# A change to a kernel

A Trainium2 kernel in Tile for eight cores. Each change is traced through the code before it is run; then its result is given, and at the end why.

## The inputs

From the reference program:

~~~python
kernel_name = 'mk_hybrid_d1_jaxref_r8_db9910'
~~~

The reference program's inputs, by name, type and shape, before any split over the cores:

~~~text
L0_attn_a_x: bfloat16 [16, 256, 256]
L0_attn_a_Wq: bfloat16 [256, 256]
L0_attn_a_Wk: bfloat16 [256, 256]
L0_attn_a_Wv: bfloat16 [256, 256]
L0_attn_a_Wo: bfloat16 [256, 256]
L0_attn_b_Wq: bfloat16 [16, 256]
L0_attn_b_Wk: bfloat16 [16, 256]
L0_attn_b_Wog: bfloat16 [256, 256]
L0_attn_b_Wig: bfloat16 [256, 256]
L0_attn_b_g_weight: bfloat16 [256]
L0_ffn_gate_cp: bfloat16 [2033]
L0_ffn_up_cp: bfloat16 [2033]
L0_ffn_down_cp: bfloat16 [2033]
~~~

## The kernel

This version passes the check below.

~~~python
import numpy as np
import ml_dtypes
import concourse.bass as bass
from concourse import mybir
from concourse.expressions import smin
BF = mybir.dt.bfloat16
F32 = mybir.dt.float32
ACT = mybir.ActivationFunctionType
ALU = mybir.AluOpType
AX = mybir.AxisListType
N_CTRL = 2033
TAPS = 8
def input_shard_spec():
    return {"L0_attn_a_x": (("core_a", "core_b", "hbm"), None, None)}
def _basis():
    n = 1024 * 256
    t = np.linspace(0.0, N_CTRL - 1.0, n, dtype=np.float64)
    i = np.clip(np.floor(t).astype(np.int64), 0, N_CTRL - 2)
    f = (t - i).astype(np.float32).astype(np.float64)
    f2, f3 = f * f, f * f * f
    w = [0.5 * (-f + 2 * f2 - f3), 0.5 * (2 - 5 * f2 + 3 * f3), 0.5 * (f + 4 * f2 - 3 * f3), 0.5 * (f3 - f2)]
    rows = np.arange(n) // 256
    r, p = rows // 128, rows % 128
    base = 254 * r + 2 * p - 4
    base = np.where(p < 2, np.maximum(254 * r - 2, 0), base)
    base = np.where(p >= 126, np.minimum(254 * r + 249, N_CTRL - TAPS), base)
    out = np.zeros((n, TAPS))
    for k in range(4):
        c = np.clip(i + k - 1, 0, N_CTRL - 1) - base
        assert c.min() >= 0 and c.max() < TAPS
        np.add.at(out, (np.arange(n), c), w[k])
    return out.reshape(8, 128, 256, TAPS).transpose(0, 1, 3, 2).reshape(8 * 128, TAPS * 256)
def kernel(tc, ins, outs):
    nc = tc.nc
    groups = [list(range(8))]
    x = ins["L0_attn_a_x"]
    out = outs[0]
    npbf = ml_dtypes.bfloat16
    c_basis = nc.inline_tensor(_basis().astype(npbf), "c_basis")
    eye = np.eye(128)
    p_ = np.arange(128)[:, None]
    t_ = np.arange(256)[None, :]
    imp = (t_ == 32 * (p_ // 16)).astype(np.float32)
    ktok = (np.arange(16)[None, :] % 8 == 4 * (np.arange(16)[None, :] // 8) + p_ // 32).astype(np.float32)
    tri = (np.arange(128)[None, :] >= p_).astype(np.float32)
    amask = np.concatenate([tri, np.ones((128, 128)), tri], 1)
    c_f32 = nc.inline_tensor(np.concatenate([imp, eye, ktok, p_ % 32 == 16], 1).astype(np.float32), "c_f32")
    c_id = nc.inline_tensor(eye.astype(npbf), "c_id")
    c_bf = nc.inline_tensor(amask.astype(npbf), "c_bf")
    pid = nc.sync.partition_id()
    pid_pool = nc.gpsimd.partition_id()
    import contextlib
    with contextlib.ExitStack() as es:
        es.enter_context(tc.block(schedule_with_timeline_sim=True))
        cst = es.enter_context(tc.sbuf_pool(name="cst", bufs=1))
        wk = es.enter_context(tc.sbuf_pool(name="wk", bufs=1))
        pss = es.enter_context(tc.psum_pool(name="pss", bufs=1))
        psm = es.enter_context(tc.psum_pool(name="psm", bufs=2))
        def mm_tile(shape, dtype=F32):
            return psm.tile(shape, dtype, name="mm", tag="m0")
        xb = cst.tile([128, 4, 256], BF, name="xb")
        xv = x.rearrange("b (t p) f -> p (b t) f", p=128)
        idt = cst.tile([128, 128], BF, name="idt")
        cbf = cst.tile([128, 384], BF, name="cbf")
        cf = cst.tile([128, 401], F32, name="cf")
        idb = idt[:]
        amask_t = cbf[:]
        imp_t = cf[:, 0:256]
        idf = cf[:, 256:384]
        spare_t = cf[:, 400:401]
        ktok_t = cf[:, 384:400].rearrange("p (t c) -> p t c", t=2)
        wnat = {}
        def wload(eng, nm):
            t = cst.tile([128, 2, 256], BF, name="n_" + nm)
            eng.dma_start(out=t[:], in_=ins[nm].rearrange("(c p) f -> p c f", p=128))
            wnat[nm] = t
        cps = [ins[nm] for nm in ("L0_ffn_gate_cp", "L0_ffn_up_cp", "L0_ffn_down_cp")]
        cpw = cst.tile([128, 3, TAPS], BF, name="cpw")
        bas = cst.tile([128, TAPS, 256], BF, name="bas")
        def window(eng, m, p0, p1, off, step):
            eng.dma_start(out=cpw[p0:p1, m, :], in_=bass.AP(cps[m], off, [[step, p1 - p0], [1, TAPS]]))
        nc.sync.dma_start(out=xb[:, 0:2, :], in_=xv[:, 0:2, :])
        nc.scalar.dma_start(out=xb[:, 2:4, :], in_=xv[:, 2:4, :])
        nc.scalar.dma_start(out=idt[:], in_=c_id[:, :])
        for m in range(3):
            window(nc.sync, m, 2, 126, pid * 254, 2)
        wload(nc.scalar, "L0_attn_a_Wq")
        wload(nc.scalar, "L0_attn_a_Wk")
        for m in range(3):
            window(nc.sync, m, 0, 2, smin(pid, 1) * 252 + (pid - smin(pid, 1)) * 254, 0)
            window(nc.gpsimd, m, 126, 128, smin(pid_pool * 254 + 249, N_CTRL - TAPS), 0)
        nc.sync.dma_start(out=bas[:].rearrange("p c h -> p (c h)"), in_=c_basis[bass.ds(pid * 128, 128), :])
        wload(nc.scalar, "L0_attn_a_Wv")
        wload(nc.sync, "L0_attn_a_Wo")
        nc.sync.dma_start(out=cbf[:], in_=c_bf[:, :])
        wb = cst.tile([16, 2, 256], BF, name="wb")
        nc.sync.dma_start(out=wb[:, 0, :], in_=ins["L0_attn_b_Wq"][:, :])
        nc.sync.dma_start(out=wb[:, 1, :], in_=ins["L0_attn_b_Wk"][:, :])
        nc.sync.dma_start(out=cf[:], in_=c_f32[:, :])
        wload(nc.sync, "L0_attn_b_Wog")
        wload(nc.sync, "L0_attn_b_Wig")
        gw = cst.tile([128, 256], BF, name="gw")
        nc.sync.dma_start(out=gw[:], in_=ins["L0_attn_b_g_weight"][:].unsqueeze(0).to_broadcast([128, 256]))
        mhalf = cst.tile([128, 2], F32, name="mhalf")
        nc.vector.memset(mhalf[:], -0.5)
        quarter = cst.tile([128, 1], F32, name="quarter")
        nc.vector.memset(quarter[:], 0.25)
        warm = cst.tile([128, 256], BF, name="warm")
        nc.vector.memset(warm[:], 0.0)
        wqT = cst.tile([128, 2, 4, 4, 32], BF, name="wqT")
        wkT = cst.tile([128, 2, 4, 4, 32], BF, name="wkT")
        nc.vector.memset(wqT[:], 0.0)
        nc.vector.memset(wkT[:], 0.0)
        def warm_up():
            wp = pss.tile([128, 256], F32, name="sp", tag="s3")
            for _ in range(26):
                nc.tensor.matmul(wp[:], warm[:, 0:128], warm[:], start=True, stop=True)
        wT_t = {}
        def transpose_w(nm):
            ps = mm_tile([128, 2, 256], BF)
            for ic in range(2):
                for oc in range(2):
                    nc.tensor.transpose(ps[:, ic, oc * 128 : oc * 128 + 128], wnat[nm][:, oc, ic * 128 : ic * 128 + 128], idb)
            return ps
        def wT(nm):
            wT_t[nm] = cst.tile([128, 2, 256], BF, name="T_" + nm)
            ps = transpose_w(nm)
            yield 250
            nc.vector.tensor_copy(wT_t[nm][:], ps[:])
            yield 350
        def wT_heads(nm, dst):
            ps = transpose_w(nm)
            yield 250
            nc.vector.tensor_copy(
                dst[:].rearrange("p c g j d -> p c (g j) d")[:, :, :, 0:16],
                ps[:].rearrange("p c (h d) -> p c h d", d=16),
            )
        bT = cst.tile([128, 2, 2, 8, 16], BF, name="bT")
        def gla_weights():
            ps = mm_tile([128, 2, 2, 16], BF)
            for m in range(2):
                for ic in range(2):
                    nc.tensor.transpose(ps[:, m, ic, :], wb[:, m, ic * 128 : ic * 128 + 128], idt[0:16, 0:16])
            yield 250
            for m in range(2):
                nc.vector.tensor_copy(bT[:, m], ps[:, m].unsqueeze(2).to_broadcast([128, 2, 8, 16]))
        diag = cst.tile([128, TAPS, 3, 128], BF, name="diag")
        mine = cst.tile([128, 2, 3, 128], BF, name="mine")
        every = cst.tile([128, 8, 768], BF, name="every")
        ev = every[:].rearrange("p r (a m f) -> p r a m f", a=2, m=3)
        def spline():
            for c in range(0, TAPS, 2):
                nc.gpsimd.affine_select(
                    diag[:, c : c + 2], cpw[:, :, c : c + 2].rearrange("p m c -> p c m").unsqueeze(3).to_broadcast([128, 2, 3, 128]),
                    pattern=[[0, 2], [0, 3], [1, 128]], compare_op=ALU.is_equal, fill=0.0, base=0, channel_multiplier=-1,
                )
            yield 1200
            for hc in range(2):
                ps = mm_tile([128, 3, 128])
                for c in range(TAPS):
                    if c == TAPS // 2:
                        yield 1000
                    nc.tensor.matmul(
                        ps[:], bas[:, c, hc * 128 : hc * 128 + 128], diag[:, c],
                        start=(c == 0), stop=(c == TAPS - 1),
                    )
                nc.vector.tensor_copy(mine[:, hc, 0:2, :], ps[:, 0:2, :])
                nc.vector.tensor_copy(mine[:, hc, 2, :].rearrange("p (q h) -> p h q", q=4), ps[:, 2, :].rearrange("p (h q) -> p h q", q=4))
                yield 1000
            with tc.collective(replica_groups=groups, shared_outs=[every[:]], sems=1) as cc:
                (recv,) = cc.sems
                cc.remote_dma_broadcast_einops(
                    every[:], mine[:].rearrange("p a m f -> p (a m f)"), remote_sem=recv, repeat="R p f -> S p R f"
                )
                cc.wait_inc(recv, 16, acquire=[every[:]])
            open_exchange()
        class Seq:
            def __init__(self, s):
                self.s, self.n = s, 0
            def tile(self, shape, dtype, name):
                return wk.tile(shape, dtype, name=name + "AB"[self.s])
            def mm(self, shape, dtype=F32):
                return psm.tile(shape, dtype, name="mm", tag="m%d" % self.s)
        unit_n = [0]
        def unit(shape):
            unit_n[0] += 1
            return pss.tile(shape, F32, name="sp", tag="s%d" % (unit_n[0] % 3))
        def layernorm(o, srcs, out=None, evac=None):
            xn = o.tile([128, 2, 256], BF, name="xn") if out is None else None
            xnv = (lambda t: xn[:, t, :]) if out is None else out
            mvs, rss = [], []
            for t in range(2):
                st = o.tile([128, 6], F32, name="st%d" % t)
                mv = o.tile([128, 2], F32, name="mv%d" % t)
                ve = o.tile([128, 1], F32, name="ve%d" % t)
                rs = o.tile([128, 1], F32, name="rs%d" % t)
                nc.vector.bn_stats(st[:], srcs[t])
                nc.vector.bn_aggr(mv[:], st[:])
                nc.vector.tensor_scalar(ve[:], mv[:, 1:2], 1e-5, None, ALU.add)
                nc.gpsimd.tensor_tensor(rs[:], ve[:], mhalf[:, 0:1], ALU.pow)
                mvs.append(mv)
                rss.append(rs)
                yield 600
            o.xT = o.tile([128, 2, 256], BF, name="xT")
            for t in range(2):
                nc.vector.tensor_scalar(xnv(t), srcs[t], mvs[t][:, 0:1], rss[t][:], ALU.subtract, ALU.mult)
                yield 400
                ps = o.mm([128, 2, 128], BF)
                for c in range(2):
                    nc.tensor.transpose(ps[:, c, :], xnv(t)[:, c * 128 : c * 128 + 128], idb)
                yield 150
                (nc.scalar.copy if evac == "act" else nc.vector.tensor_copy)(o.xT[:, :, 128 * t : 128 * t + 128], ps[:])
            yield 300
        def attention(o):
            o.q = o.tile([128, 4, 256], BF, name="qT")
            o.k = o.tile([128, 4, 256], BF, name="kT")
            o.p0 = o.tile([128, 4, 4, 256], BF, name="p0")
            o.p1 = o.tile([128, 4, 4, 128], BF, name="p1")
            o.va = o.tile([128, 2, 16, 17], BF, name="va")
            nc.vector.memset(o.va[:, :, :, 16:17], 1.0)
            yield from layernorm(o, [xb[:, 2 * o.s, :], xb[:, 2 * o.s + 1, :]])
            if o.s == 0:
                for nm, dst in (("L0_attn_a_Wq", wqT), ("L0_attn_a_Wk", wkT)):
                    yield from wT_heads(nm, dst)
            yield o.proj_delay
            for gp in range(2):
                for w, dst in ((wqT, o.q), (wkT, o.k)):
                    ps = o.mm([128, 2, 256])
                    for g2 in range(2):
                        for ic in range(2):
                            nc.tensor.matmul(
                                ps[:, g2, :], w[:, ic, 2 * gp + g2].rearrange("p j d -> p (j d)"), o.xT[:, ic, :],
                                start=(ic == 0), stop=(ic == 1),
                            )
                    yield 400
                    if dst is o.q or o.s == 1:
                        nc.vector.tensor_copy(dst[:, 2 * gp : 2 * gp + 2, :], ps[:])
                    else:
                        nc.scalar.copy(dst[:, 2 * gp : 2 * gp + 2, :], ps[:])
            yield o.score_delay
            yield from probs(o)
            yield 300
            for t in range(2):
                yield ("spawn", stream1(o, t), 0)
                yield 900
        def probs(o, rows=16):
            first = o.s == 0
            for kind, gp, js in ((0, 0, (0, 1)), (0, 0, (2, 3)), (0, 1, (0, 1)), (0, 1, (2, 3)), (1, 0, (0, 1)), (1, 0, (2, 3))):
                sps = {j: pss.tile([128, 2, 256], F32, name="sp", tag="s%d" % j) for j in js}
                if kind == 0:
                    for g2 in range(2):
                        for j in js:
                            g = 2 * gp + g2
                            nc.tensor.matmul(sps[j][:, g2, :], o.k[32 * j : 32 * j + rows, g, 0:128], o.q[32 * j : 32 * j + rows, g, :], start=True, stop=True, tile_position=(32 * j, 0))
                else:
                    for g in range(4):
                        for j in js:
                            nc.tensor.matmul(sps[j][:, g // 2, 128 * (g % 2) : 128 * (g % 2) + 128], o.k[32 * j : 32 * j + rows, g, 128:256], o.q[32 * j : 32 * j + rows, g, 128:256], start=True, stop=True, tile_position=(32 * j, 0))
                for j in js:
                    if kind == 0:
                        p = o.p0[:, 2 * gp : 2 * gp + 2, j, :]
                        nc.scalar.activation(p, sps[j][:], ACT.Exp, scale=0.25)
                    else:
                        p = o.p1[:, :, j, :]
                        nc.scalar.activation(p, sps[j][:].rearrange("p a (b q) -> p (a b) q", b=2), ACT.Exp, scale=0.25)
                    if kind == 1:
                        yield 400
                        nc.gpsimd.affine_select(
                            p, p, pattern=[[0, 4], [1, 128]], compare_op=ALU.is_ge, fill=0.0, base=0, channel_multiplier=-1,
                        )
                    else:
                        nc.gpsimd.affine_select(
                            p[:, :, 0:128], p[:, :, 0:128],
                            pattern=[[0, 2], [1, 128]], compare_op=ALU.is_ge, fill=0.0, base=0, channel_multiplier=-1,
                        )
                if not first:
                    yield 960 if kind == 0 else 160
                first = False
                if rows == 16 and o.s == 0 and (kind, gp, js[0]) == (0, 0, 2):
                    yield from wT("L0_attn_a_Wv")
                if rows == 16 and (kind, gp, js[0]) == (0, 1, 0):
                    ps = o.mm([128, 2, 256])
                    for t in range(2):
                        for ic in range(2):
                            nc.tensor.matmul(ps[:, t, :], o.xT[:, ic, t * 128 : t * 128 + 128], wT_t["L0_attn_a_Wv"][:, ic, :], start=(ic == 0), stop=(ic == 1))
                    nc.vector.tensor_copy(o.va[:, :, :, 0:16], ps[:].rearrange("p t (h d) -> p t h d", d=16))
        def attend(o, t, check=True):
            pv = o.mm([128, 16, 17])
            for g in range(4):
                for j in range(4):
                    h = 4 * g + j
                    if t == 0:
                        nc.tensor.matmul(pv[:, h, :], o.p0[:, g, j, 0:128], o.va[:, 0, h, :], start=True, stop=True)
                    else:
                        nc.tensor.matmul(pv[:, h, :], o.p0[:, g, j, 128:256], o.va[:, 0, h, :], start=True, stop=False)
                        nc.tensor.matmul(pv[:, h, :], o.p1[:, g, j, :], o.va[:, 1, h, :], start=False, stop=True)
            yield 400 if t == 0 else 900
            at = o.tile([128, 16, 16], BF, name="at%d" % t)
            rec = o.tile([128, 16, 1], F32, name="rec%d" % t)
            nc.vector.reciprocal(rec[:], pv[:, :, 16:17])
            if check:
                nc.vector.tensor_tensor(low[:, 2 * o.s + t, :], pv[:, :, 16], rec[:, :, 0], ALU.min)
            nc.vector.tensor_tensor(at[:], pv[:, :, 0:16], rec[:].to_broadcast([128, 16, 16]), ALU.mult)
            yield 600
            pT = o.mm([128, 2, 128], BF)
            for c in range(2):
                nc.tensor.transpose(pT[:, c, :], at[:, 8 * c : 8 * c + 8, :].rearrange("p h d -> p (h d)"), idb)
            yield 200
            aT = o.tile([128, 2, 128], BF, name="aT%d" % t)
            nc.vector.tensor_copy(aT[:], pT[:])
            yield 300
            ps = o.mm([128, 256])
            x1 = o.x1[t]
            for c in range(2):
                nc.tensor.matmul(ps[:], aT[:, c, :], wT_t["L0_attn_a_Wo"][:, c, :], start=(c == 0), stop=(c == 1))
            yield 250
            nc.vector.tensor_tensor(x1[:], xb[:, 2 * o.s + t, :], ps[:], ALU.add)
            yield 400
            if t == 0 and o.s == 1:
                dummy = o.tile([128, 1], F32, name="dummy")
                nc.scalar.activation(dummy[:], o.p1[:, 3, 3, 127:128], ACT.Silu)
        def stream1(o, t):
            yield from attend(o, t)
            if o.s == 0:
                yield from ffn(o, t, o.x1[t], o.x2[t])
            else:
                yield from layernorm1(o, t, o.x1[t][:], o.xn[t][:], o.xm[t])
        def stream2(o, t):
            if o.s == 1:
                yield from ffn(o, t, o.x1[t], o.x2[t], o.xm[t])
            x3 = o.tile([128, 256], F32, name="x3%d" % t)
            yield from gla(o, t, o.x2[t], x3)
            y = o.tile([128, 256], BF, name="y%d" % t)
            yield from ffn(o, t, x3, y)
            send(o, t, y)
        def attention_with_max(o):
            nm = o.tile([128, 4, 128], BF, name="nm")
            for t in range(2):
                nk = 128 * (t + 1)
                nc.vector.memset(nm[:], 0.0)
                for gp in range(2):
                    for j in range(4):
                        sp = pss.tile([128, 2, 256], F32, name="sp", tag="s%d" % j)
                        for g2 in range(2):
                            g = 2 * gp + g2
                            nc.tensor.matmul(
                                sp[:, g2, 0:nk], o.q[32 * j : 32 * j + 16, g, 128 * t : 128 * t + 128], o.k[32 * j : 32 * j + 16, g, 0:nk],
                                start=True, stop=True, tile_position=(32 * j, 0),
                            )
                        sc = o.tile([128, 2, 256], F32, name="sc")
                        nc.scalar.copy(sc[:, :, 0:nk], sp[:, :, 0:nk])
                        nc.gpsimd.affine_select(
                            sc[:, :, 128 * t : nk], sc[:, :, 128 * t : nk],
                            pattern=[[0, 2], [-1, 128]], compare_op=ALU.is_ge, fill=-3.0e38, base=0, channel_multiplier=1,
                        )
                        mx = o.tile([128, 2], F32, name="mx")
                        nc.vector.tensor_reduce(mx[:], sc[:, :, 0:nk], AX.X, ALU.max)
                        nc.vector.tensor_scalar(nm[:, 2 * gp : 2 * gp + 2, 32 * j + 16], mx[:], -1.0, None, ALU.mult)
                pt = o.mm([128, 4, 128], BF)
                for g in range(4):
                    nc.tensor.transpose(pt[:, g, :], nm[:, g, :], idb)
                tt = slice(128 * t, 128 * t + 128)
                nc.vector.tensor_tensor(o.q[:, :, tt], o.q[:, :, tt], pt[:], ALU.add)
                yield 0
            nc.vector.tensor_scalar(o.k[:], o.k[:], spare_t, None, ALU.add)
            yield from probs(o, 17)
            for t in range(2):
                yield from attend(o, t, False)
        def again(o):
            yield from attention_with_max(o)
            for t in range(2):
                if o.s == 0:
                    yield from ffn(o, t, o.x1[t], o.x2[t])
                else:
                    yield from layernorm1(o, t, o.x1[t][:], o.xn[t][:], o.xm[t])
        def layernorm1(o, t, src, xn, xT=None):
            st = o.tile([128, 6], F32, name="st%d" % t)
            mv = o.tile([128, 2], F32, name="mv%d" % t)
            ve = o.tile([128, 1], F32, name="ve%d" % t)
            rs = o.tile([128, 1], F32, name="rs%d" % t)
            if xT is None:
                xT = o.tile([128, 2, 128], BF, name="xT%d" % t)
            nc.vector.bn_stats(st[:], src)
            nc.vector.bn_aggr(mv[:], st[:])
            nc.vector.tensor_scalar(ve[:], mv[:, 1:2], 1e-5, None, ALU.add)
            yield 700
            nc.gpsimd.tensor_tensor(rs[:], ve[:], mhalf[:, 0:1], ALU.pow)
            yield 600
            nc.vector.tensor_scalar(xn, src, mv[:, 0:1], rs[:], ALU.subtract, ALU.mult)
            yield 400
            ps = o.mm([128, 2, 128], BF)
            for c in range(2):
                nc.tensor.transpose(ps[:, c, :], xn[:, c * 128 : c * 128 + 128], idb)
            yield 250
            nc.scalar.copy(xT[:], ps[:])
            yield 350
            return xT
        def ffn(o, t, src, dst, xT=None):
            if xT is None:
                xn = o.tile([128, 256], BF, name="xn%d" % t)
                xT = yield from layernorm1(o, t, src[:], xn[:])
            inter = o.tile([128, 8, 128], BF, name="inter%d" % t)
            for u in range(4):
                pu = unit([128, 2, 2, 128])
                for m in range(2):
                    for i2 in range(2):
                        for hc in range(2):
                            nc.tensor.matmul(pu[:, m, i2, :], ev[:, 2 * u + i2, hc, m, :], xT[:, hc, :], start=(hc == 0), stop=(hc == 1))
                sg = o.tile([128, 2, 128], BF, name="sg%d%d" % (t, u % 2))
                nc.scalar.activation(sg[:], pu[:, 0], ACT.Silu)
                nc.vector.tensor_tensor(inter[:, 2 * u : 2 * u + 2, :], sg[:], pu[:, 1], ALU.mult)
                yield 550
            yield 700
            ps = o.mm([128, 256])
            for n in range(8):
                nc.tensor.matmul(
                    ps[:].rearrange("p (r h) -> p r h", r=8), inter[:, n, :],
                    ev[:, :, n % 2, 2, 32 * (n // 2) : 32 * (n // 2) + 32],
                    start=(n == 0), stop=(n == 7),
                )
            yield 600
            nc.vector.tensor_tensor(dst[:], src[:], ps[:], ALU.add)
            yield 400
        def gla(o, t, src, dst):
            if t == 0:
                o.cat = o.tile([128, 2, 768], BF, name="cat")
                o.kh = o.tile([128, 2, 128], BF, name="kh")
                o.P = o.tile([128, 256], F32, name="P")
            cat, kh, P = o.cat, o.kh, o.P
            tt = slice(128 * t, 128 * t + 128)
            xT = yield from layernorm1(o, t, src[:], cat[:, t, 0:256])
            pz = o.mm([128, 3, 128])
            for ic in range(2):
                nc.tensor.matmul(pz[:, 0, 0:16], xT[:, ic, :], bT[:, 1, ic, 0, :], start=(ic == 0), stop=(ic == 1))
            for m in (1, 0):
                for ic in range(2):
                    nc.tensor.matmul(pz[:, 1 + m, :], bT[:, m, ic].rearrange("p c d -> p (c d)"), xT[:, ic, :], start=(ic == 0), stop=(ic == 1))
            ta = o.tile([128, 16], F32, name="ta%d" % t)
            tb = o.tile([128, 16], F32, name="tb%d" % t)
            a1 = o.tile([128, 16], F32, name="a1%d" % t)
            r1 = o.tile([128, 16], F32, name="r1%d" % t)
            rep = o.tile([128, 2, 8, 16], F32, name="rep%d" % t)
            th = o.tile([128, 128], F32, name="th%d" % t)
            sq = o.tile([128, 128], F32, name="sq%d" % t)
            R = o.tile([128, 128], F32, name="R%d" % t)
            qh = o.tile([128, 128], BF, name="qh%d" % t)
            yield 300
            nc.scalar.activation(ta[:], pz[:, 0, 0:16], ACT.Tanh, scale=0.5)
            nc.scalar.activation(tb[:], ta[:], ACT.Tanh, scale=0.25, bias=quarter[:])
            nc.scalar.activation(th[:], pz[:, 2, :], ACT.Tanh, scale=0.5)
            nc.scalar.activation(sq[:], pz[:, 1, :], ACT.Silu)
            nc.gpsimd.tensor_tensor(cat[:, t, 512:768], cat[:, t, 0:256], gw[:], ALU.mult)
            py = pss.tile([128, 256], F32, name="sp", tag="s3")
            for ic in range(2):
                nc.tensor.matmul(py[:], xT[:, ic, :], wT_t["L0_attn_b_Wog"][:, ic, :], start=(ic == 0), stop=(ic == 1))
            yield 400
            nc.vector.tensor_scalar(a1[:], tb[:], -0.5, 0.5, ALU.mult, ALU.add)
            nc.vector.reciprocal(r1[:], a1[:])
            nc.vector.tensor_tensor(
                rep[:, 1], r1[:].unsqueeze(1).to_broadcast([128, 8, 16]),
                ktok_t[:, t, :].unsqueeze(2).to_broadcast([128, 8, 16]), ALU.mult,
            )
            nc.vector.tensor_copy(rep[:, 0], a1[:].unsqueeze(1).to_broadcast([128, 8, 16]))
            nc.scalar.copy(cat[:, t, 256:512], py[:])
            yield 600
            pr = o.mm([128, 2, 128])
            for m in (1, 0):
                nc.tensor.transpose(pr[:, m, :], rep[:, m].rearrange("p c d -> p (c d)"), idf)
            yield 400
            nc.vector.tensor_tensor_scan(R[:], imp_t[:, tt], pr[:, 1, :], 0.0, ALU.add, ALU.mult)
            nc.vector.tensor_tensor_scan(P[:, tt], imp_t[:, tt], pr[:, 0, :], 0.0 if t == 0 else P[:, 127:128], ALU.add, ALU.mult)
            nc.vector.scalar_tensor_tensor(kh[:, t, :], th[:], 1.0, R[:], ALU.add, ALU.mult)
            nc.vector.scalar_tensor_tensor(qh[:], sq[:], 0.125, P[:, tt], ALU.mult, ALU.mult)
            yield 1200
            pA = o.mm([128, 2, 128])
            for b in range(t + 1):
                nc.tensor.matmul(pA[:, b, :], kh[:, b, :], qh[:], start=True, stop=True)
            A = o.tile([128, 2, 128], BF, name="A%d" % t)
            yield 250
            nc.vector.tensor_tensor(A[:, t, :], pA[:, t, :], amask_t[:, 0:128], ALU.mult)
            if t == 1:
                nc.scalar.copy(A[:, 0, :], pA[:, 0, :])
            yield 300
            ss = o.tile([128, 1], F32, name="ss%d" % t)
            sil = o.tile([128, 256], F32, name="sil%d" % t)
            junk = o.tile([128, 256], BF, name="junk%d" % t)
            po = o.mm([128, 2, 256])
            pg = pss.tile([128, 256], F32, name="sp", tag="s3")
            def through(dd, seg, last=True):
                for b in range(t + 1):
                    nc.tensor.matmul(dd, A[:, b, :], cat[:, b, 256 * seg : 256 * seg + 256], start=(b == 0), stop=(last and b == t))
            through(po[:, 0, :], 0)
            through(po[:, 1, :], 2)
            through(pg[:], 1, False)
            for ic in range(2):
                nc.tensor.matmul(pg[:], xT[:, ic, :], wT_t["L0_attn_b_Wig"][:, ic, :], start=False, stop=(ic == 1))
            nc.scalar.activation(junk[:], po[:, 0, :], ACT.Square, scale=1.0 / 16, accum_out=ss[:])
            nc.scalar.activation(sil[:], pg[:], ACT.Silu)
            yield 700
            ve = o.tile([128, 1], F32, name="gve%d" % t)
            nc.vector.tensor_scalar(ve[:], ss[:], 1e-5, None, ALU.add)
            rs = o.tile([128, 1], F32, name="grs%d" % t)
            nc.gpsimd.tensor_tensor(rs[:], ve[:], mhalf[:, 0:1], ALU.pow)
            yield 800
            tm = o.tile([128, 256], F32, name="tm%d" % t)
            nc.vector.scalar_tensor_tensor(tm[:], po[:, 1, :], rs[:], sil[:], ALU.mult, ALU.mult)
            nc.vector.tensor_tensor(dst[:], tm[:], src[:], ALU.add)
            yield 800
        ov = out.rearrange("(r b) (t p) f -> b t p r f", r=8, p=128)
        fins = [[cst.tile([128, 8, 256], BF, name="fin%d%d" % (q, t)) for t in range(2)] for q in range(2)]
        exchange = []
        def open_exchange():
            exchange.append(es.enter_context(tc.collective(replica_groups=groups, shared_outs=[f[:] for ff in fins for f in ff], sems=4)))
        def send(o, t, y):
            cc, fin = exchange[0], fins[o.s][t]
            recv = cc.sems[2 * o.s + t]
            cc.remote_dma_broadcast_einops(fin[:], y[:], remote_sem=recv, repeat="R p f -> S p R f")
            cc.wait_inc(recv, 16, acquire=[fin[:]])
            (nc.sync if t == 0 else nc.scalar).dma_start(out=ov[o.s, t], in_=fin[:])
        def other_weights():
            yield from wT("L0_attn_a_Wo")
            yield 3000
            yield from gla_weights()
            yield from wT("L0_attn_b_Wog")
            yield from wT("L0_attn_b_Wig")
        def warm_up():
            wp = pss.tile([128, 256], F32, name="sp", tag="s3")
            for _ in range(26):
                nc.tensor.matmul(wp[:], warm[:, 0:128], warm[:], start=True, stop=True)
            yield 0
        def run(threads):
            heap = [(t0, n, g) for n, (t0, g) in enumerate(threads)]
            count = len(heap)
            while heap:
                now, n, g = min(heap)
                heap.remove((now, n, g))
                try:
                    step = next(g)
                except StopIteration:
                    continue
                if isinstance(step, tuple):
                    heap.append((now + step[2], count, step[1]))
                    count += 1
                    step = 0
                heap.append((now + step, n, g))
        sa, sb = Seq(0), Seq(1)
        sa.proj_delay, sb.proj_delay = 0, 3000
        sa.score_delay, sb.score_delay = 300, 300
        E = mybir.EngineType
        for o in (sa, sb):
            o.x1 = [o.tile([128, 256], F32, name="x1%d" % t) for t in range(2)]
            o.x2 = [o.tile([128, 256], F32, name="x2%d" % t) for t in range(2)]
        sb.xn = [sb.tile([128, 256], BF, name="xm%d" % t) for t in range(2)]
        sb.xm = [sb.tile([128, 2, 128], BF, name="xTm%d" % t) for t in range(2)]
        low = cst.tile([128, 4, 16], F32, name="low")
        ones = cst.tile([128, 1], BF, name="ones")
        nc.vector.memset(ones[:], 1.0)
        run([(0, warm_up()), (100, attention(sa)), (700, attention(sb)), (3500, spline()), (11000, other_weights())])
        lo = cst.tile([128, 1], F32, name="lo")
        nc.vector.tensor_reduce(lo[:], low[:].rearrange("p a h -> p (a h)"), AX.X, ALU.min)
        fine = cst.tile([128, 1], BF, name="fine")
        nc.vector.tensor_scalar(fine[:], lo[:], 1e-30, None, ALU.is_ge)
        pc = sb.mm([1, 1])
        nc.tensor.matmul(pc[:], ones[:], fine[:], start=True, stop=True)
        cnt = cst.tile([1, 1], mybir.dt.int32, name="cnt")
        nc.vector.tensor_copy(cnt[:], pc[:])
        n_fine = nc.values_load(cnt[:], engines=(E.PE, E.Activation, E.DVE, E.Pool), min_val=0, max_val=128)
        with tc.If(n_fine < 128, preferred_fallthrough_block=False):
            run([(0, again(sa))])
            run([(0, again(sb))])
        run([(0, stream2(sa, 0)), (2000, stream2(sa, 1)), (500, stream2(sb, 0)), (1500, stream2(sb, 1))])
~~~

## The check

Each version is built for the chip and then run in the instruction-level simulator with its race detector on. The run must end, and the outputs must be finite and agree with the reference within bounds. A version can fail by a data race, a semaphore race, a deadlock, NaN or inf, wrong values, a read of memory that it has not written, or a refusal by the build. The simulator fills memory that was never written with NaN and refuses most reads of bytes that still belong to an earlier tile. Tile gives a tile its slot at its first write; tiles of one tag take their slots in the order in which the code first writes them, while other ready work may be reordered; a deadlock over slots is found when the kernel is built.

## Change 1, to the kernel above

~~~diff
--- before.py
+++ after.py
@@ -116,6 +116,7 @@
             for _ in range(26):
                 nc.tensor.matmul(wp[:], warm[:, 0:128], warm[:], start=True, stop=True)
         wT_t = {}
+        E = mybir.EngineType
         def transpose_w(nm):
             ps = mm_tile([128, 2, 256], BF)
             for ic in range(2):
@@ -176,7 +177,7 @@
             open_exchange()
         class Seq:
             def __init__(self, s):
-                self.s, self.n = s, 0
+                self.s, self.ready = s, 0
             def tile(self, shape, dtype, name):
                 return wk.tile(shape, dtype, name=name + "AB"[self.s])
             def mm(self, shape, dtype=F32):
@@ -241,7 +242,7 @@
             yield from probs(o)
             yield 300
             for t in range(2):
-                yield ("spawn", stream1(o, t), 0)
+                yield ("spawn", front(o, t), 0)
                 yield 900
         def probs(o, rows=16):
             first = o.s == 0
@@ -299,8 +300,10 @@
             rec = o.tile([128, 16, 1], F32, name="rec%d" % t)
             nc.vector.reciprocal(rec[:], pv[:, :, 16:17])
             if check:
-                nc.vector.tensor_tensor(low[:, 2 * o.s + t, :], pv[:, :, 16], rec[:, :, 0], ALU.min)
+                nc.vector.tensor_tensor(o.low[:, t, :], pv[:, :, 16], rec[:, :, 0], ALU.min)
             nc.vector.tensor_tensor(at[:], pv[:, :, 0:16], rec[:].to_broadcast([128, 16, 16]), ALU.mult)
+            if check and t == 1:
+                yield ("spawn", guard(o), 0)
             yield 600
             pT = o.mm([128, 2, 128], BF)
             for c in range(2):
@@ -319,20 +322,35 @@
             if t == 0 and o.s == 1:
                 dummy = o.tile([128, 1], F32, name="dummy")
                 nc.scalar.activation(dummy[:], o.p1[:, 3, 3, 127:128], ACT.Silu)
-        def stream1(o, t):
-            yield from attend(o, t)
-            if o.s == 0:
-                yield from ffn(o, t, o.x1[t], o.x2[t])
-            else:
-                yield from layernorm1(o, t, o.x1[t][:], o.xn[t][:], o.xm[t])
-        def stream2(o, t):
-            if o.s == 1:
-                yield from ffn(o, t, o.x1[t], o.x2[t], o.xm[t])
+        def front(o, t, check=True):
+            yield from attend(o, t, check)
+            yield from layernorm1(o, t, o.x1[t][:], o.xm[t][:], o.xmT[t])
+            o.ready += check
+        s3_held = []
+        def stream(o, t):
+            yield from ffn(o, t, o.x1[t], o.x2[t], o.xmT[t])
             x3 = o.tile([128, 256], F32, name="x3%d" % t)
             yield from gla(o, t, o.x2[t], x3)
             y = o.tile([128, 256], BF, name="y%d" % t)
             yield from ffn(o, t, x3, y)
             send(o, t, y)
+        def guard(o):
+            lo = o.tile([128, 1], F32, name="lo")
+            nc.vector.tensor_reduce(lo[:], o.low[:].rearrange("p a h -> p (a h)"), AX.X, ALU.min)
+            fine = o.tile([128, 1], BF, name="fine")
+            nc.vector.tensor_scalar(fine[:], lo[:], 1e30, None, ALU.is_ge)
+            pc = o.mm([1, 1])
+            nc.tensor.matmul(pc[:], ones[:], fine[:], start=True, stop=True)
+            cnt = o.tile([1, 1], mybir.dt.int32, name="cnt")
+            nc.vector.tensor_copy(cnt[:], pc[:])
+            yield 2500 if o.s == 0 else 4000
+            while o.ready < 2 or s3_held:
+                yield 50
+            n_fine = nc.values_load(cnt[:], engines=(E.PE, E.Activation, E.DVE, E.Pool))
+            with tc.If(n_fine < 128, preferred_fallthrough_block=True):
+                run([(0, attention_with_max(o))])
+            for t in range(2):
+                yield ("spawn", stream(o, t), [[0, 1500], [0, 1000]][o.s][t])
         def attention_with_max(o):
             nm = o.tile([128, 4, 128], BF, name="nm")
             for t in range(2):
@@ -365,14 +383,7 @@
             nc.vector.tensor_scalar(o.k[:], o.k[:], spare_t, None, ALU.add)
             yield from probs(o, 17)
             for t in range(2):
-                yield from attend(o, t, False)
-        def again(o):
-            yield from attention_with_max(o)
-            for t in range(2):
-                if o.s == 0:
-                    yield from ffn(o, t, o.x1[t], o.x2[t])
-                else:
-                    yield from layernorm1(o, t, o.x1[t][:], o.xn[t][:], o.xm[t])
+                yield from front(o, t, False)
         def layernorm1(o, t, src, xn, xT=None):
             st = o.tile([128, 6], F32, name="st%d" % t)
             mv = o.tile([128, 2], F32, name="mv%d" % t)
@@ -451,6 +462,7 @@
             nc.scalar.activation(sq[:], pz[:, 1, :], ACT.Silu)
             nc.gpsimd.tensor_tensor(cat[:, t, 512:768], cat[:, t, 0:256], gw[:], ALU.mult)
             py = pss.tile([128, 256], F32, name="sp", tag="s3")
+            s3_held.append(py)
             for ic in range(2):
                 nc.tensor.matmul(py[:], xT[:, ic, :], wT_t["L0_attn_b_Wog"][:, ic, :], start=(ic == 0), stop=(ic == 1))
             yield 400
@@ -462,6 +474,7 @@
             )
             nc.vector.tensor_copy(rep[:, 0], a1[:].unsqueeze(1).to_broadcast([128, 8, 16]))
             nc.scalar.copy(cat[:, t, 256:512], py[:])
+            s3_held.remove(py)
             yield 600
             pr = o.mm([128, 2, 128])
             for m in (1, 0):
@@ -546,26 +559,12 @@
         sa, sb = Seq(0), Seq(1)
         sa.proj_delay, sb.proj_delay = 0, 3000
         sa.score_delay, sb.score_delay = 300, 300
-        E = mybir.EngineType
         for o in (sa, sb):
             o.x1 = [o.tile([128, 256], F32, name="x1%d" % t) for t in range(2)]
             o.x2 = [o.tile([128, 256], F32, name="x2%d" % t) for t in range(2)]
-        sb.xn = [sb.tile([128, 256], BF, name="xm%d" % t) for t in range(2)]
-        sb.xm = [sb.tile([128, 2, 128], BF, name="xTm%d" % t) for t in range(2)]
-        low = cst.tile([128, 4, 16], F32, name="low")
+            o.xm = [o.tile([128, 256], BF, name="xm%d" % t) for t in range(2)]
+            o.xmT = [o.tile([128, 2, 128], BF, name="xmT%d" % t) for t in range(2)]
+            o.low = o.tile([128, 2, 16], F32, name="low")
         ones = cst.tile([128, 1], BF, name="ones")
         nc.vector.memset(ones[:], 1.0)
         run([(0, warm_up()), (100, attention(sa)), (700, attention(sb)), (3500, spline()), (11000, other_weights())])
-        lo = cst.tile([128, 1], F32, name="lo")
-        nc.vector.tensor_reduce(lo[:], low[:].rearrange("p a h -> p (a h)"), AX.X, ALU.min)
-        fine = cst.tile([128, 1], BF, name="fine")
-        nc.vector.tensor_scalar(fine[:], lo[:], 1e-30, None, ALU.is_ge)
-        pc = sb.mm([1, 1])
-        nc.tensor.matmul(pc[:], ones[:], fine[:], start=True, stop=True)
-        cnt = cst.tile([1, 1], mybir.dt.int32, name="cnt")
-        nc.vector.tensor_copy(cnt[:], pc[:])
-        n_fine = nc.values_load(cnt[:], engines=(E.PE, E.Activation, E.DVE, E.Pool), min_val=0, max_val=128)
-        with tc.If(n_fine < 128, preferred_fallthrough_block=False):
-            run([(0, again(sa))])
-            run([(0, again(sb))])
-        run([(0, stream2(sa, 0)), (2000, stream2(sa, 1)), (500, stream2(sb, 0)), (1500, stream2(sb, 1))])
~~~

### Trace

1. The diff, in order.
 - `E` moves up to before `transpose_w`.
 - `Seq.n` becomes `ready`, starting at 0.
 - `attention` spawns `front` in place of `stream1`.
 - `attend` writes `o.low[:, t, :]` and, for t = 1 with `check`, spawns `guard(o)`.
 - `front`, `stream` and `guard` are new. `guard` compares `lo` with `1e30` (before: `1e-30`), drops `min_val`/`max_val`, and sets `preferred_fallthrough_block=True`.
 - `again` goes; `attention_with_max` ends with `front(o, t, False)`.
 - `gla` records `py` (tag s3) in `s3_held`.
 - `xm`, `xmT` and `low` now exist for both sequences; the tail check and the second `run` go.

2. Threshold. `low` holds min(sum, 1/sum). One of those is at most 1 for any positive finite sum, so `lo` is at most 1 and `lo >= 1e30` is false everywhere. `fine` is 0, `pc` is 0, `cnt` is 0, and `0 < 128` takes the branch on every core, for both sequences. The fallback now decides the values, so its arithmetic matters.

3. Fallback arithmetic. For t = 0, nk = 128; for t = 1, nk = 256. Each `sp` is [128, 2, 256] fp32, exactly one 2 KiB bank, with j = 0..3 on tags s0..s3, so no two row tiles share a bank. `sc[:, :, 0:nk]` is written and the same range is reduced, so no unwritten byte is read. The select keeps partition − key ≥ 0, which is causal. `nm[:, 2gp:2gp+2, 32j+16]` gets −max; the rest is memset. The transpose puts −max in row 32j+16 of `pt`. Does q already hold something there? `wqT` is zero outside d 0..15, so that row is 0 before the add. `spare_t` is 1 exactly where p % 32 == 16, so k gains a 1 there. With `rows=17` the score becomes s − max. Rounding max to bf16 shifts all keys of a query alike and cancels in the normalisation. k is changed only after both t have used rows of 16. The values hold.

4. Are the results of the branch the ones used later? `front(o, t, False)` rewrites `o.x1[t]`, `o.xm[t]` and `o.xmT[t]`, which are tiles made outside the branch and written first by the earlier `front`. `stream` reads `o.x1[t]` and `o.xmT[t]` after the `If`. `o.va` is intact. `check` is False, so no nested guard appears and `ready` gains 0.

5. Reads of `low`. For sequence A by generator time: `front(sa,0)` starts at 10800 and writes `low[:,0]` at 11200; `front(sa,1)` starts at 11700 and writes `low[:,1]` at 12600, then spawns the guard. Both columns are written before `tensor_reduce`. For B: 14660 and 16060. This closes.

6. PSUM tiles live across the `If`. Could a tile written before the branch and read after it block a tile of its tag inside? The branch uses s0..s3 and the sequence's own m tag (two slots). Times for A: layer norm 100 to 2700, weights to 3200, projections to 4800, scores from 5100, probs to 10500. `front(sa,1)` ends at 11700 + 900 + 600 + 200 + 300 + 250 + 400 + 2300 = 16650, when `ready` is 2. The guard polls from 15100, so the `If` is traced just after 16650.

7. Who holds what at 16650? The `yield 400` in kind 1 of `probs` leaves the second `sps` unread, which would be dangerous on s1 or s3. B's probs run 8200 + 6·960 = 13960, so they are over. `spline` (3500 to 8700) has released m0. `other_weights` runs 11000, 11600, 14600, 14850, 15450, 16050, so its last m0 tile was read at 15700. B's fronts use m1, which A's branch never touches. The `pc` tile was read by `cnt` before the first yield. No blocking tile is found.

8. The second `If`. `front(sb,1)` ends at 15160 + 2650 + 2300 = 20110; the guard waits until 20060 and then for `ready`, so about 20110 to 20160. A's stream 0 starts near 16700: four units end at 18900, then 19600, and its `ps` on m0 is live to about 20200. Stream 1 starts near 18200 and is still in units, whose `pu` is read before each yield. B's branch uses m1 and s tags. A's `gla` reaches `py` only after 20600, and `s3_held` covers that in any case. `pg` is written and read with no yield between. The tags do not cross.

9. The `s3_held` loop itself: could the guard spin for ever? `py` is appended and removed 400 later by another thread, and the poll yields 50, so time advances. `ready` reaches 2 because each `front` adds True once. It ends.

10. `gla` order for t = 1. `cat`, `kh` and `P` are made by t = 0; t = 1 trails by 1500 (A) or 1000 (B) with equal durations, so `P[:, 127:128]`, `kh[:, 0]` and `cat[:, 0]` are written in code order first. `ev` is filled and awaited in `spline` before any `ffn`.

11. Collective. `exchange` is opened near 8700 and stays open across both branches; the sends come after each sequence's own branch and outside it. The branch contains no DMA, and its engines are PE, Activation, DVE and Pool, the four that `values_load` names. Every core takes the same path.

12. Legality. `guard` reuses the operand shapes of the removed tail: [128,32] fp32 reduce, [1,1] matmul, int32 copy from PSUM by VectorE, which the Trainium skill's PSUM page permits. No Pool instruction touches PSUM. `values_load` without bounds gives only an unbounded value used in one comparison; the printed code shows no indexing by it. SBUF grows by about 2 KiB.

13. Forecast. The riskiest new access is a branch writing tags s0..s3 while another thread is suspended; steps 7 and 8, with `while o.ready < 2 or s3_held`, close it. The always-taken fallback computes the same softmax. The remaining doubt is the taken branch under the race detector and the dropped bounds. A pass is expected.

Verdict before the run: it passes the check (chance of passing: 73 in 100).

### Result

The version passed the check.

## Why change 1 passed

A near version deadlocked:

~~~text
concourse.bass_interp.DeadlockException: Deadlock detected!
Tile mv1A_1037 (needed by I-686, BassTileConditionalBlock from kernel.py::346) is waiting for a slot of tag 'mv1A' (without tag= or offset=, a tile's tag is its name) of pool 'wk' (bufs=1); all of that tag's slots are held by mv1A_650.
If the tiles on a line above must be live at the same time, raise bufs= for their tag or give some of them another tag.
Core 0, ins I-1051, InstMatmult from kernel.py::415 deadlocked waiting for instruction I-989, InstTensorCopy from kernel.py::402 to complete in instruction I-1051
[cut]
~~~

From that version to this one:

~~~diff
--- before.py
+++ after.py
@@ -178,5 +178,5 @@
         class Seq:
             def __init__(self, s):
-                self.s, self.n = s, 0
+                self.s, self.ready = s, 0
             def tile(self, shape, dtype, name):
                 return wk.tile(shape, dtype, name=name + "AB"[self.s])
@@ -326,4 +326,6 @@
             yield from attend(o, t, check)
             yield from layernorm1(o, t, o.x1[t][:], o.xm[t][:], o.xmT[t])
+            o.ready += check
+        s3_held = []
         def stream(o, t):
             yield from ffn(o, t, o.x1[t], o.x2[t], o.xmT[t])
@@ -337,5 +339,5 @@
             nc.vector.tensor_reduce(lo[:], o.low[:].rearrange("p a h -> p (a h)"), AX.X, ALU.min)
             fine = o.tile([128, 1], BF, name="fine")
-            nc.vector.tensor_scalar(fine[:], lo[:], 1e-30, None, ALU.is_ge)
+            nc.vector.tensor_scalar(fine[:], lo[:], 1e30, None, ALU.is_ge)
             pc = o.mm([1, 1])
             nc.tensor.matmul(pc[:], ones[:], fine[:], start=True, stop=True)
@@ -343,4 +345,6 @@
             nc.vector.tensor_copy(cnt[:], pc[:])
             yield 2500 if o.s == 0 else 4000
+            while o.ready < 2 or s3_held:
+                yield 50
             n_fine = nc.values_load(cnt[:], engines=(E.PE, E.Activation, E.DVE, E.Pool))
             with tc.If(n_fine < 128, preferred_fallthrough_block=True):
@@ -459,4 +463,5 @@
             nc.gpsimd.tensor_tensor(cat[:, t, 512:768], cat[:, t, 0:256], gw[:], ALU.mult)
             py = pss.tile([128, 256], F32, name="sp", tag="s3")
+            s3_held.append(py)
             for ic in range(2):
                 nc.tensor.matmul(py[:], xT[:, ic, :], wT_t["L0_attn_b_Wog"][:, ic, :], start=(ic == 0), stop=(ic == 1))
@@ -470,4 +475,5 @@
             nc.vector.tensor_copy(rep[:, 0], a1[:].unsqueeze(1).to_broadcast([128, 8, 16]))
             nc.scalar.copy(cat[:, t, 256:512], py[:])
+            s3_held.remove(py)
             yield 600
             pr = o.mm([128, 2, 128])
~~~

The weak place is a one-slot `wk` tile that is live when `guard` traces its `tc.If`. Tile schedules a conditional block as one unit, so nothing outside can run between its instructions. If such a tile was written before the block, is last read by work that must follow the block, and another tile of its tag is first written inside, the block waits for its own successor.

The near version's message names `mv1A`, `bufs=1`, held by `mv1A_650` and needed by a `BassTileConditionalBlock`.

By the yields, `front(sa,1)` enters `layernorm1` at 14350 and writes `mv`; the `tensor_scalar` that reads `mv` and `rs` comes at 15650, and it also reads `o.x1[1]`, which the block rewrites. The guard, spawned at 12600, resumes after `yield 2500` at 15100, between the two. Inside the block `front(o, 1, False)` needs the tag again. `mv1A_650` is this tile: the only other `mv1A` traced before the block, the one in `layernorm`, is last read at 1850. The matmul waiting for I-989 is likely a consequence.

Here `o.ready += check` runs only after `layernorm1` returns, and `while o.ready < 2 or s3_held:` holds A's block until 16650, after the last read. B's delay of 4000 ends at 20060, after its own read at 19110.

With `1e30` the branch is always taken, so the simulator ran the fallback too. A chip run: not run.

The trace in hindsight. The outcome was right, but the main reason was only partly reached. Step 6 computed that `ready` is 2 at 16650, which decides the case, yet it asked only about "PSUM tiles live across the `If`" and left out the one-slot `wk` tiles.

Step 13 is false in "The riskiest new access is a branch writing tags s0..s3": the near run blocked on `mv1A` in `wk`.

Step 12 is false in "reuses the operand shapes of the removed tail: [128,32] fp32 reduce": the removed tail reduced [128, 64].

Step 8 runs 50 late: the units end at 18850, not "18900"; the next point is 19550, not "19600"; `ps` lives to 20150.

Step 10 is loose in "awaited in `spline`": `cc.wait_inc` there only declares the count and executes nothing; the later reads of `every` in `ffn` wait for it. Its conclusion about `ev` holds.

The pass settles, in the simulator, the doubts about the taken branch and the dropped bounds.

To carry over. When a conditional block is traced from one of several interleaved generators, list every one-slot tag of which the block first writes another tile, SBUF as well as PSUM, and check that no tile of that tag written before the block still has a reader traced after it that must follow the block.
